# A change to a kernel

A Trainium2 kernel in Tile. Each change is traced through the code before it is run; then its result is given, and at the end why.

## The inputs

From the reference program:

~~~python
kernel_name = 'mk_xattn_ffn_d2_seqx_r4_1a9d7b'
~~~

The reference program's inputs, by name, type and shape:

~~~text
x: float32 [4, 512, 512]
ctx_1024: float32 [4, 512, 256]
L0_xattn_in_proj_w: float32 [512, 256]
L0_xattn_conv_w: float32 [512, 4]
L0_xattn_conv_b: float32 [512]
L0_xattn_x_proj_w: float32 [48, 512]
L0_xattn_dt_proj_w: float32 [512, 16]
L0_xattn_dt_proj_b: float32 [512]
L0_xattn_A_log: float32 [512, 16]
L0_xattn_D: float32 [512]
L0_ffn_gate_weight: float32 [64, 512]
L0_ffn_gate_up_proj: float32 [64, 384, 512]
L0_ffn_down_proj: float32 [64, 512, 192]
L0_ffn_similarity: float32 [64, 64]
L1_xattn_Wq: float32 [512, 2048]
L1_xattn_Wk: float32 [256, 2048]
L1_xattn_Wv: float32 [256, 2048]
L1_xattn_Wo: float32 [2048, 512]
L1_xattn_gq: float32 [128]
L1_xattn_gk: float32 [128]
L1_ffn_w1: float32 [2048, 512]
L1_ffn_w2: float32 [512, 2048]
~~~

## The kernel

This version passes the check below. Parts that the changes do not touch are left out, as marked.

~~~python
from contextlib import ExitStack
import concourse.bass as bass
import concourse.tile as tile
from concourse import mybir
from concourse._compat import with_exitstack
from concourse.masks import make_identity
F32 = mybir.dt.float32
F16 = mybir.dt.float16
BF16 = mybir.dt.bfloat16
F8 = mybir.dt.float8e4
I16 = mybir.dt.int16
I32 = mybir.dt.int32
# ... lines 13 to 16 left out
PSUM = bass.MemoryType.PSUM
DRAM = bass.MemoryType.DRAM
P = 128
B, S, DM = 4, 512, 512
NT = B * S // P
NC = DM // P
# ... lines 23 to 26 left out
E, TOPK, SEL, FI = 64, 8, 4, 192
# ... lines 28 to 30 left out
         (264, 40), (256, 46), (248, 54), (240, 58), (232, E))
THREE = 40
FIRST = 3
LESS = [(m - less, end) for (m, end), less in zip(ROOMS, [m for m, _ in ROOMS[1:]] + [0])]
ROOM = [next(m for m, end in ROOMS if i < end) for i in range(E)]
BASE = [2 * i + min(i, THREE) for i in range(E + 1)]
ROWS = [sum(ROOM[:i]) for i in range(E + 1)]
NB = BASE[E]
NOV = (B * S * TOPK - (ROOM[-1] - P + 1)) // P
# ... lines 40 to 45 stand in the diff
class Common:
    def __init__(self, tc, pool):
        nc = tc.nc
        self.tc, self.nc, self.pool = tc, nc, pool
        self.ident = pool.tile([P, P], F32, name="ident")
        make_identity(nc, self.ident)
        self.ones = pool.tile([P, P], F32, name="ones")
        nc.vector.memset(self.ones, 1.0)
        self.half = pool.tile([P, 1], F32, name="mhalf")
# ... lines 55 to 63 left out
def rsqrt(nc, pool, out, v, tag):
    shape = list(out.shape)
    r = pool.tile(shape, F32, name=f"rs_r_{tag}", tag=f"rs_r_{tag}")
    t = pool.tile(shape, F32, name=f"rs_t_{tag}", tag=f"rs_t_{tag}")
# ... lines 68 to 73 left out
def layernorm_stats(nc, pool, xs, tag):
    n = len(xs)
    mv = pool.tile([P, n, 2], F32, name=f"mv_{tag}", tag=f"mv_{tag}")
    for i, x in enumerate(xs):
# ... lines 78 to 85 left out
class Plan:
    def __init__(self):
        self.steps, self.count, self.now = [], 0, 0
    def at(self, time, f, *a):
        self.steps.append((time, self.count, f, a))
        self.count += 1
    def run(self):
        while self.steps:
            step = min(self.steps, key=lambda x: x[:2])
            self.steps.remove(step)
            self.now, _, f, a = step
            f(*a)
class Stats:
    def __init__(self, cm, x_all, pool, work):
        self.cm, self.x_all, self.work = cm, x_all, work
        self.all = [pool.tile([P, 2, 4], F32, name=f"s_all{i}") for i in range(NT // 2)]
# ... lines 102 to 114 left out
class Gate:
    W = E + SEL
    def __init__(self, cm, x_all, w, dr, const, work, rows, turned, psum, stats):
        self.cm, self.x_all, self.dr, self.stats = cm, x_all, dr, stats
        self.work, self.rows, self.turned, self.psum = work, rows, turned, psum
# ... lines 120 to 133 left out
    def turn(self, t):
        xn = self.s[t]
        pt = self.s[t] = self.turned.tile([P, NC, P], F32, name="g_pt", tag="pt")
        for c in range(NC):
            self.nc.tensor.transpose(pt[:, c, :], xn[:, c * P:(c + 1) * P], self.cm.ident)
    def take(self, t):
        if t % 2 == 0:
            self.s["xT"] = self.work.tile([P, NC, 2, P], F32, name="g_xT")
        self.nc.scalar.copy(self.s["xT"][:, :, t % 2, :], self.s.pop(t))
    def logits(self, t):
        nc, xT = self.nc, self.s.pop("xT")
# ... lines 145 to 177 left out
def ssm_phase(ctx, cm, x_all, w, kv, router_stats):
    tc, nc = cm.tc, cm.nc
    pool = {n: ctx.enter_context(tc.tile_pool(name=f"a_p{n}", bufs=n)) for n in (1, 2, 3, 4, 5)}
    cp = ctx.enter_context(tc.tile_pool(name="a_const", bufs=1))
    small = ctx.enter_context(tc.tile_pool(name="a_small", bufs=2))
    dp = ctx.enter_context(tc.tile_pool(name="a_dram", bufs=1, space=DRAM))
    ps = ctx.enter_context(tc.tile_pool(name="a_ps", bufs=1, space=PSUM))
    py = ctx.enter_context(tc.tile_pool(name="a_py", bufs=1, space=PSUM))
# ... lines 186 to 208 left out
    for n, shape in (("conv_w", [P, NC, DC]), ("conv_b", [P, NC]), ("D", [P, NC])):
# ... lines 210 to 215 left out
    for at, rows_ in ((slice(0, DR), slice(0, DR)), (slice(R // 2, R), slice(DR, DR + 2 * DS))):
# ... lines 217 to 257 left out
            nc.tensor.matmul(pin, winT[:, k, c * P:(c + 1) * P], s["ctx"][:, k, :],
                             start=k == 0, stop=k == KC - 1)
# ... lines 260 to 311 left out
    def rows(b, g):
        for name, row in (("bb", g * NG), ("cb", DS + g * NG)):
# ... lines 314 to 359 left out
        at = slice(kc * P, (kc + 1) * P)
        for k in range(KC):
            nc.tensor.matmul(pv, st[b]["ctx"][:, k, at], Wv[:, k, :], start=k == 0,
                             stop=k == KC - 1)
# ... lines 364 to 377 left out
    def decays(q, early=False):
# ... lines 379 to 413 left out
    def direct(b, c):
        st[b]["Du"] = pool[1].tile([P, S], F32, name="Du")
        nc.scalar.activation(st[b]["Du"], st[b]["u"][c], AF.Copy, scale=vecs["D"][:, c:c + 1])
    def gate(b, c):
        s = st[b]
        pg = ps.tile([P, NC, P], F32, name="pgz", tag="pa")
# ... lines 420 to 427 left out
        t = pool[1].tile([P, NC, P], F32, name="yg")
# ... lines 429 to 464 left out
    keys = Keys(cm, w, kv, cm.k_small, lambda n: pool[1].tile([P, S], F32, name=f"k_{n}"),
                lambda shape, name: ps.tile(shape, F32, name=name, tag=banks[name]),
# ... lines 467 to 470 left out
    def key_task(b, h, bank):
# ... lines 472 to 479 left out
        for j, (s, bank) in enumerate(((14, "pa"), (22, "pin"), (24, "pin"), (26, "pin"), (30, "pin"))):
# ... lines 481 to 518 left out
    for q, (b, c, i) in enumerate(seq):
# ... lines 520 to 530 left out
        if i == 1:
            direct(b, c)
# ... lines 533 to 553 left out
        elif q > 0 and not ahead_of:
# ... lines 555 to 569 left out
    for q in (len(seq), len(seq) + 1):
        for ends in (False, True):
            key_steps(q, ends)
    assert not key_plan
    result(B - 1, NC - 1)
def bmid(ap, n):
    return ap.unsqueeze(1).to_broadcast([ap.shape[0], n, ap.shape[1]])
@with_exitstack
def moe_phase(ctx, cm, x_all, w, kv, dr, router_stats, out):
    tc, nc = cm.tc, cm.nc
    order = ctx.enter_context(ExitStack())
    order.enter_context(tc.manual_schedule())
    ssm_phase(cm, x_all, w, kv, router_stats)
    keep = ctx.enter_context(tc.tile_pool(name="b_keep", bufs=1))
    dp = ctx.enter_context(tc.tile_pool(name="b_dram", bufs=1, space=DRAM))
    y_dram = dp.tile([ROWS[E], DM], F32, name="y_dram")
    z_dram = dp.tile([NOV * P, DM], F32, name="z_dram")
    r = dict(wk=keep.tile([P, NT, TOPK], F32, name="wk"),
             pos=keep.tile([P, NT, TOPK], I32, name="pos"),
             nov=keep.tile([E, 1], F32, name="nov"),
# ... lines 590 to 595 stand in the diff
        r["tok"] = more.tile([P, 3, E], I32, name="tok")
        r["widx"] = more.tile([P, E], I32, name="widx")
        keys = Keys(cm, w, kv, cm.k_small, None, None, None)
# ... lines 599 to 611 stand in the diff
    for t in range(NT):
        for k in range(TOPK):
            combine_slot(cm, gp, x_all, y_dram, wk, pos, t, k)
def combine_slot(cm, pool, x_all, y_dram, wk, pos, t, k):
    nc = cm.nc
    yg = gather(nc, pool, "yg", DM, y_dram[:, :], pos[:, t, k:k + 1])
    nc.vector.scalar_tensor_tensor(x_all[:, t, :], yg, wk[:, t, k:k + 1], x_all[:, t, :],
                                   ALU.mult, ALU.add)
@with_exitstack
def route(ctx, cm, x_all, w, dr, router_stats, r, more, late, keys, ex):
    tc, nc = cm.tc, cm.nc
    cp = ctx.enter_context(tc.tile_pool(name="r_const", bufs=1))
    p2 = ctx.enter_context(tc.tile_pool(name="r_p2", bufs=2))
    p3 = ctx.enter_context(tc.tile_pool(name="r_p3", bufs=3))
    ps = ctx.enter_context(tc.tile_pool(name="r_ps", bufs=1, space=PSUM))
    pt2 = ctx.enter_context(tc.tile_pool(name="r_pt", bufs=2, space=PSUM))
# ... lines 628 to 630 left out
    LOW, SL = 11, TOPK
    HALF = NT // 2
    c = {}
    def small_psum(shape, dtype=F32):
        return ps.tile(shape, dtype, name="psmall")
    def iota(shape, name, pattern, mult=0, dtype=I32, long=False):
        t = late.tile(shape, dtype, name=name, tag="hq") if long else cp.tile(shape, dtype, name=name)
        gp.iota(t, pattern=pattern, base=0, channel_multiplier=mult)
        return t
    def cast(t, name, dtype=F32):
        f = c[name] = cp.tile(list(t.shape), dtype, name=name)
# ... lines 642 to 652 left out
    def made(name, shape, pattern, mult=0, dtype=F32):
        casts.append((iota(shape, f"{name}_i", pattern, mult, long=name == "bias"), name, dtype))
    def before():
# ... lines 656 to 658 left out
        casts.append((t, "before", F16))
# ... lines 660 to 667 left out
    router = Gate(cm, x_all, w, dr, cp, p2, p3, pt2, pl1, router_stats)
    nc.sync.dma_start(sim, w["similarity"])
    k_ctx = cp.tile([P, CTX // P, S], F32, name="k_ctx")
    left = [(1, h) for h in list(range(H // 2, H)) + list(range(5, H // 2))]
    left += [(b, h) for b in (2, 3) for h in range(5, H // 2)]
    banks = dict(pk="k", kpss="k")
# ... lines 674 to 678 left out
    ctx = {1: k_ctx}
# ... lines 680 to 682 left out
    kTs = []
    def key_row(n):
        if n == "sq":
            return cp.tile([P, S], F32, name="k_sq")
        if not kTs:
            t = late.tile([P, 2, S], F32, name="k_kT", tag="hq")
# ... lines 689 to 691 left out
    keys.row = key_row
    keys.psum = lambda shape, name: pl1.tile(shape, F32, name=name, tag=banks[name])
    keys.ctx = lambda b: (ctx[b], 0)
# ... lines 695 to 777 left out
        at = slice(h * HALF, (h + 1) * HALF)
# ... lines 779 to 785 left out
        at = slice(h * HALF, (h + 1) * HALF)
        v = p2.tile([P, HALF, TOPK], I32, name="v")
        vec.tensor_scalar(v, top[:, at, :], -1.0, None, ALU.add)
        for out, op, by in ((col, ALU.arith_shift_right, 7), (lin, ALU.bitwise_and, P - 1)):
# ... lines 790 to 805 left out
    def tokens(t):
        if t == 0:
            c["list"] = pt2.tile([P, 3 * E], F32, name="plist", tag="pt")
# ... lines 809 to 816 left out
    def places():
# ... lines 818 to 823 left out
        ks = cp.tile([E, E], F32, name="keys")
# ... lines 825 to 828 left out
        c["at"] = cp.tile([E, E], F16, name="at")
        vec.tensor_scalar(c["at"], c["e"][0:E, :], place, None, ALU.is_equal)
    def weight_rows():
        pp = small_psum([P, E])
        pe.matmul(pp, c["lanes"], c["at"], start=True, stop=True)
        rows = cp.tile([P, E], F32, name="rows")
# ... lines 835 to 875 left out
    for t in range(0, NT, 2):
# ... lines 877 to 887 left out
        if 2 <= t <= 14:
            some_key(kpss="k")
            keys.evict()
# ... lines 891 to 898 left out
        elif casts:
            cast(*casts.pop(0))
    keys.squares()
    keys.take()
    counts(NT - 2)
    assert not casts
    def key_ends():
        keys.squares()
        keys.take()
    def two_keys():
        some_key("g_pl")
        key_ends()
        keys.evict()
    T = 0
    plan.at(T + 0.6, some_key)
    plan.at(T + 0.6, keys.evict)
    plan.at(T + 0.7, mapping)
    plan.at(T + 0.8, two_keys)
    plan.at(T + 4.8, key_ends)
# ... lines 918 to 926 left out
    plan.at(U - 0.3, keys.evict)
    plan.at(U - 0.2, two_keys)
    plan.at(U + 0.1, key_ends)
    for t in (4, 7, 10, 13):
        plan.at(U + 1.8 * t + 3.1, some_key)
        plan.at(U + 1.8 * t + 3.1, keys.evict)
        plan.at(U + 1.8 * (t + 1) + 3.1, key_ends)
    plan.at(U + 5, places)
    plan.at(U + 6, weight_rows)
    plan.at(U + 7, ex.load_weights, 0)
    plan.at(U + 7, ex.load_weights, 1)
# ... lines 938 to 940 left out
    plan.at(U + 1.8 * NT + 4, to_places)
    for f in (some_key, keys.evict, two_keys, key_ends):
        plan.at(U + 1.8 * NT + 5, f)
    plan.run()
    assert not left
class Keys:
    KC = CTX // P
    KB = S // P
    def __init__(self, cm, w, kv, small, row, psum, ctx, direct=None):
# ... lines 950 to 955 stand in the diff
        for h in range(h0, h1, HG):
            cols = slice(h * HD, min(h + HG, h1) * HD)
            (queue or self.nc.sync).dma_start(t[:, :, cols.start - h0 * HD:cols.stop - h0 * HD],
                                   self.w["Wk"][:, cols].rearrange("(k p) e -> p k e", p=P))
        for h in range(h0, h1):
            self.wk[h] = t[:, :, (h - h0) * HD:(h - h0 + 1) * HD]
    def task(self, b, h):
        ctx, at = self.ctx(b)
        pk = self.psum([HD, S], "pk")
        for k in range(self.KC):
            self.nc.tensor.matmul(pk, self.wk[h][:, k, :], ctx[:, k, at:at + S], start=k == 0,
                                  stop=k == self.KC - 1)
        self.pk = b, h, pk
    def evict(self):
        if self.pk is None:
            return
        b, h, pk = self.pk
# ... lines 973 to 979 stand in the diff
            return
        i, sq = self.sq
        pss = self.psum([P, self.KB], "kpss")
        for j in range(self.KB):
            self.nc.tensor.matmul(pss[:, j:j + 1], sq[:, j * P:(j + 1) * P], self.cm.ones[:, 0:1],
                                  start=True, stop=True)
        self.sq, self.pss = None, (i, pss)
    def take(self):
        if self.pss is None:
            return
        i, pss = self.pss
        if self.direct is None:
            ms = self.small.tile([P, self.KB], F32, name="k_ms")
        else:
            ms, self.direct = self.direct[:, 0:self.KB], self.direct[:, self.KB:]
        self.nc.scalar.activation(ms, pss, AF.Copy, bias=EPS, scale=1.0 / HD)
        if self.direct is None:
            self.nc.sync.dma_start(self.kv["ms"][:, i * self.KB:(i + 1) * self.KB], ms)
        self.pss = None
def gather(nc, pool, name, width, table, index):
    n = index.shape[0]
    t = pool.tile([P, width], F32, name=name)
    nc.gpsimd.indirect_dma_start(out=t[0:n, :], out_offset=None, in_=table,
                                 in_offset=bass.IndirectOffsetOnAxis(ap=index, axis=0))
    return t
class Expert:
    def __init__(self, cm, wp, sp, yp, ps, pg, po, w, xn_dram):
        self.cm, self.nc = cm, cm.nc
        self.wp, self.sp, self.yp, self.ps, self.pg, self.po = wp, sp, yp, ps, pg, po
# ... lines 1009 to 1014 left out
    def load_rows(self, s, toks, n=None):
        s["n"] = n or [t.shape[0] for t in toks]
        s["xg"] = [gather(self.nc, self.wp, f"xg{min(j, 1)}", DM, self.xn_dram[:, :], t)
                   for j, t in enumerate(toks)]
    def load_weights(self, s, widx):
        nc = self.nc
        s["wg"] = gather(nc, self.wp, "wg", NC * 2 * FI, self.w["gate_up"], widx).rearrange(
            "p (c f) -> p c f", c=NC)
        s["wd"] = gather(nc, self.wp, "wd", 2 * DM, self.w["down"], widx).rearrange(
            "p (j h) -> p j h", j=2)
    def turn_x(self, s, j):
# ... lines 1026 to 1028 left out
        if j == 0:
            s["xT"] = self.sp.tile([P, NC, 3 * P], F32, name="xT")
        n = s["n"][j]
        pt = self.ps.tile([P, NC, P], F32, name="pt")
        for c in range(NC):
            nc.tensor.transpose(pt[:, c, 0:n], s["xg"][j][0:n, c * P:(c + 1) * P],
                                self.cm.ident[0:n, 0:n])
        out = s["xT"][:, :, j * P:j * P + n]
        (nc.vector.tensor_copy if j == 1 else nc.scalar.copy)(out, pt[:, :, 0:n])
# ... lines 1038 to 1050 left out
        at = slice(j * P, j * P + n)
        nc.vector.tensor_copy(out[:, 1, :, at], t[:, NC:, 0:n])
        nc.scalar.copy(out[:, 0, :, at], t[:, 0:NC, 0:n])
    def gate_up(self, s, m):
        nc, n = self.nc, sum(s["n"])
        if m == 0:
            s["pg"] = []
            s["sg"] = self.sp.tile([P, 2, 3 * P], F32, name="sg")
            s["h"] = self.sp.tile([P, 2, 3 * P], F32, name="h")
        pgs, sg, h = s["pg"], s["sg"], s["h"]
        pg = self.pg.tile([P, 3 * P], F32, name="pg")
        for c in range(NC):
            nc.tensor.matmul(pg[:, 0:n], s["wg"][:, c, m * P:(m + 1) * P], s["xT"][:, c, 0:n],
                             start=c == 0, stop=c == NC - 1)
        pgs.append(pg)
        if m == 0:
            nc.scalar.activation(sg[:, 0, 0:n], pg[:, 0:n], AF.Silu)
        elif m == 1:
            nc.scalar.activation(sg[FL:, 1, 0:n], pg[0:FL, 0:n], AF.Silu)
            nc.vector.tensor_tensor(h[FL:, 1, 0:n], sg[FL:, 1, 0:n], pg[FL:, 0:n], ALU.mult)
        else:
            nc.vector.tensor_tensor(h[:, 0, 0:n], sg[:, 0, 0:n], pg[:, 0:n], ALU.mult)
            nc.scalar.copy(h[0:FL, 1, 0:n], h[FL:, 1, 0:n])
    def down(self, s, outs):
        nc, n, h, wd, W = self.nc, s["n"], s["h"], s["wd"], DM // 2
        rows = [slice(j * P, j * P + m) for j, m in enumerate(n)]
        halves = slice(0, FL), slice(FL, P)
        narrow = len(n) == 3 and n[2] <= P // 2
        wide = n[:2] if narrow else n
        pos = [self.po.tile([P, DM], F32, name="po") for _ in n]
        for j, m in enumerate(wide):
            nc.tensor.matmul(pos[j][0:m, :], h[:, 0, rows[j]], wd[:, 0, :], start=True, stop=False)
        if narrow:
            parts = [(pos[2][i * FL:i * FL + n[2], 0:W], slice(i * W, (i + 1) * W))
                     for i in range(2)]
            for out, at in parts:
                nc.tensor.matmul(out, h[:, 0, rows[2]], wd[:, 0, at], start=True, stop=False)
            for (out, at), half in zip(parts, halves):
                nc.tensor.matmul(out, h[half, 1, rows[2]], wd[half, 1, at], start=False, stop=True)
        for j, m in enumerate(wide):
            half = halves[j % 2]
            nc.tensor.matmul(pos[j][0:m, :], h[half, 1, rows[j]], wd[half, 1, :], start=False,
                             stop=True)
        for j, (m, out) in enumerate(zip(n, outs)):
            yo = self.yp.tile([P, DM], F32, name="yo")
# ... lines 1096 to 1101 left out
            else:
                (nc.scalar.copy if j == 1 else nc.vector.tensor_copy)(yo[0:m, :], pos[j][0:m, :])
                nc.sync.dma_start(out, yo[0:m, :])
class Experts:
    def __init__(self, cm, w, dr, y_dram, r, wp):
        self.cm, self.w, self.dr, self.y_dram, self.r, self.wp = cm, w, dr, y_dram, r, wp
        self.st = [{} for _ in range(E)]
        self.ex = Expert(cm, wp, None, None, None, None, None, w, dr["xn"])
    def load_weights(self, i):
        if i < E:
            self.ex.load_weights(self.st[i], self.r["widx"][:, i:i + 1])
    def load_rows(self, i):
        if i < E:
            n = [min(P, ROOM[i] - j * P) for j in range(BASE[i + 1] - BASE[i])]
            self.ex.load_rows(self.st[i], [
                self.r["tok"][0:m if j < len(n) - 1 else -(-m // 16) * 16, j, i:i + 1]
                for j, m in enumerate(n)], n)
# ... lines 1119 to 1128 stand in the diff
        ex.yp = ctx.enter_context(tc.tile_pool(name="e_y", bufs=3))
        ex.ps = ctx.enter_context(tc.tile_pool(name="e_ps", bufs=2, space=PSUM))
        ex.pg = ctx.enter_context(tc.tile_pool(name="e_pg", bufs=3, space=PSUM))
        ex.po = ctx.enter_context(tc.tile_pool(name="e_po", bufs=3, space=PSUM))
        ex.tp = ctx.enter_context(tc.tile_pool(name="e_xt", bufs=1))
        tp = ctx.enter_context(tc.tile_pool(name="e_t", bufs=2))
        ctx_k = late_contexts(keys, self.w, late)
        slots, norms = slot_tasks(cm, self.dr, kv, self.r, more, ex.ps)
        halves = tern.tasks(tp, ex.ps)
        tasks = [f for pair in zip(slots, halves) for f in pair]
# ... lines 1139 to 1145 stand in the diff
        for i in range(E + 2):
            self.load_rows(i + 2)
            self.load_weights(i + 2)
            for m in range(3):
                if 1 <= i <= E:
                    ex.gate_up(st[i - 1], m)
                if m == 0 and held:
                    held.pop()()
                if i < E and (i < FIRST or m < len(st[i]["n"]) - 1):
                    ex.turn_x(st[i], m)
            self.last(i, ex.join_last)
            self.last(i + 1, ex.turn_last)
            if i >= 2:
                ends = list(range(ROWS[i - 2], ROWS[i - 1], P)) + [ROWS[i - 1]]
                ex.down(st[i - 2], [self.y_dram[r0:r1, :] for r0, r1 in zip(ends, ends[1:])])
                while tasks and not held and done < (i - 1) * many / QUOTA:
                    left = tasks.pop(0)()
# ... lines 1163 to 1168 stand in the diff
    ctx = {}
    for b, tag in ((2, "Th"), (3, "hq")):
        ctx[b] = late.tile([P, CTX // P, S], F32, name="k_ctx", tag=tag)
        keys.nc.sync.dma_start(ctx[b], w["ctxT"][:, b * S:(b + 1) * S].rearrange(
            "(k p) s -> p k s", p=P))
    return ctx
def slot_tasks(cm, dr, kv, r, pool, ps):
    nc = cm.nc
    vec, gp, act, pe = nc.vector, nc.gpsimd, nc.scalar, nc.tensor
# ... lines 1178 to 1182 left out
    top = pool.tile([P, NT, TOPK], F32, name="slot_top")
    def rooms():
        place, room, nov = r["place"], r["room"], r["nov"]
        t = pool.tile([E, 1], F32, name="s_t")
        for n, (less, end) in enumerate(LESS):
            out = room if n == 0 else t
            vec.tensor_scalar(out, place, float(end), float(less), ALU.is_lt, ALU.mult)
# ... lines 1190 to 1195 left out
        first = c["first"] = pool.tile([E, 1], F32, name="s_first")
        for n, (less, end) in enumerate(LESS):
            out = first if n == 0 else t
            vec.tensor_scalar(out, place, float(end), float(less), ALU.min, ALU.mult)
            if n > 0:
                vec.tensor_tensor(first, first, t, ALU.add)
# ... lines 1202 to 1207 left out
        vec.tensor_tensor(first, first, e, ALU.subtract)
    def many():
        pp = ps.tile([1, 1], F32, name="pmany", tag="pt")
        pe.matmul(pp, r["nov"], cm.ones[0:E, 0:1], start=True, stop=True)
        vec.tensor_copy(r["many"], pp)
    def row(name):
        d = pool.tile([E, E], F32, name="s_diag")
        vec.tensor_scalar(d, cm.ident[0:E, 0:E], c[name], None, ALU.mult)
        def left():
            pp = ps.tile([P, E], F32, name="prow", tag="pt")
            pe.matmul(pp, cm.ones[0:E, :], d, start=True, stop=True)
            c[name] = pool.tile([P, E], F32, name=f"s_{name}_row")
            vec.tensor_copy(c[name], pp)
        return left
    def load():
        nc.sync.dma_start(wt, dr["z"][:, :, 0, 0:E].rearrange("t p e -> p t e"))
    def weigh(n):
        if n == 0:
            vec.tensor_tensor(wt, wt, r["m48"][:, :, 0, :], ALU.mult)
        elif n == 1:
# ... lines 1228 to 1232 left out
    def remap(q):
        at = slice(q * NC, (q + 1) * NC)
        pt = ps.tile([E, NC, P], F32, name="pwT", tag="pt")
# ... lines 1236 to 1239 left out
        def left():
# ... lines 1241 to 1251 left out
            vec.tensor_tensor(codes, codes, bmid(c["first"], NT), ALU.add)
# ... lines 1253 to 1264 left out
            vec.tensor_reduce(r["wk"][:, :, k:k + 1], tmp, AX.X, ALU.add)
# ... lines 1266 to 1268 left out
        vec.tensor_tensor(r["wk"], r["wk"], f, ALU.mult)
        vec.tensor_scalar(f, top, -1.0, 0.0, ALU.add, ALU.max)
        vec.tensor_copy(r["pos"], f)
    KB = S // P
    late = {b * H + h for b, h in KEYS_LATE}
# ... lines 1274 to 1280 left out
    def key_norms(step):
# ... lines 1282 to 1290 left out
        else:
            a0, a1 = (step - 2) * P, min((step - 1) * P, n)
            pt = ps.tile([P, P], F32, name="kpt", tag="pt")
            pe.transpose(pt[0:a1 - a0, :], c["rk"][:, a0:a1], cm.ident)
            rows = pool.tile([P, P], F32, name="krows")
# ... lines 1296 to 1310 left out
def rest(ctx, cm, x_all, w, xn_dram, z_dram, r, many):
    tc, nc = cm.tc, cm.nc
    vec, gp = nc.vector, nc.gpsimd
    cp = ctx.enter_context(tc.tile_pool(name="o_const", bufs=1))
    p2 = ctx.enter_context(tc.tile_pool(name="o_p2", bufs=2))
    shape = [P, NT, TOPK]
    def iota(shape, name, pattern, mult=0, dtype=F32):
# ... lines 1318 to 1330 left out
    with tc.tile_pool(name="o_ps", bufs=1, space=PSUM) as ps:
        ends = []
# ... lines 1333 to 1359 left out
        ef, inner, over, wo, row = (cp.tile(shape, F32, name=f"o_{n}")
# ... lines 1361 to 1382 left out
        pos = cp.tile(shape, I32, name="o_pos")
# ... lines 1384 to 1387 left out
        for name, op, by in (("blk", ALU.arith_shift_right, 7), ("lin", ALU.bitwise_and, P - 1)):
# ... lines 1389 to 1408 left out
        rows = cp.tile([P, NOV], F32, name="o_rows")
# ... lines 1410 to 1416 left out
    wp = ctx.enter_context(tc.tile_pool(name="o_w", bufs=1))
    ps = ctx.enter_context(tc.tile_pool(name="o_eps", bufs=1, space=PSUM))
    pg = ctx.enter_context(tc.tile_pool(name="o_pg", bufs=3, space=PSUM))
    ex = Expert(cm, wp, wp, wp, ps, pg, ps, w, xn_dram)
    with tc.For_i(0, many, 1) as i:
        at = wp.tile([P, 2], I32, name="o_at")
        vec.tensor_copy(at[:, 0:1], tok[:, bass.ds(i, 1)])
        vec.tensor_copy(at[:, 1:2], widx[:, bass.ds(i, 1)])
        s = ex.load(at[:, 1:2], [at[:, 0:1]])
        ex.turn_x(s, 0)
        for m in range(3):
            ex.gate_up(s, m)
        ex.down(s, [z_dram[bass.ds(i * P, P), :]])
    combine(cm, x_all, z_dram, wo, pos)
class Ternary:
    def __init__(self, cm, keep, w):
        self.cm, self.w = cm, w
        self.out = [keep.tile([P, NC * DH], F8, name=f"w{n}") for n in (1, 2)]
        self.mean = [keep.tile([P, 1], F32, name=f"wmean{n}") for n in (1, 2)]
        self.identb = keep.tile([P, P], BF16, name="identb")
        self.part = [keep.tile([P, 2 * NC], F32, name=f"part{n}") for n in (1, 2)]
        self.ws = [keep.tile([P, 1], F32, name=f"ws{n}") for n in (1, 2)]
    def tasks(self, pool, ps):
        cm, nc = self.cm, self.cm.nc
        L = NC * DH // (2 * NC)
        def load(n, c):
# ... lines 1443 to 1446 left out
            else:
                k = L // DM
# ... lines 1449 to 1452 left out
        loads = [(n, c) for n in range(2) for _ in range(2) for c in range(2 * NC)]
        ready = []
        def fetch():
            if loads:
                ready.append(load(*loads.pop(0)))
        def add(n, c):
            nc.vector.tensor_reduce(self.part[n][:, c:c + 1], ready.pop(0), AX.X, ALU.add,
                                    apply_absolute_value=True)
            fetch()
        def mean(n):
            one = pool.tile([P, 1], F32, name="wone")
            nc.vector.tensor_reduce(one, self.part[n], AX.X, ALU.add)
            def left():
                pm = ps.tile([P, 1], F32, name="pm", tag="pt")
                nc.tensor.matmul(pm, cm.ones, one, start=True, stop=True)
                nc.vector.tensor_scalar(self.mean[n], pm, 1.0 / (DM * DH), EPS, ALU.mult, ALU.max)
                nc.vector.reciprocal(self.ws[n], self.mean[n])
            return left
        def round_(n, c):
# ... lines 1472 to 1475 left out
                                 saturate=False)
            fetch()
        nc.vector.tensor_copy(self.identb, cm.ident)
        calls = [(fetch,), (fetch,)]
        for n in range(2):
            calls += [(add, n, c) for c in range(2 * NC)] + [(mean, n)]
            calls += [(round_, n, c) for c in range(2 * NC)]
        return [lambda f=f, a=a: f(*a) for f, *a in calls]
def quantize(nc, out, t, scale):
# ... lines 1485 to 1491 stand in the diff
    pmm = ctx.enter_context(tc.tile_pool(name="c_pmm", bufs=3, space=PSUM))
    psc = ctx.enter_context(tc.tile_pool(name="c_psc", bufs=2, space=PSUM))
    ptr = ctx.enter_context(tc.tile_pool(name="c_ptr", bufs=2, space=PSUM))
    pav = ctx.enter_context(tc.tile_pool(name="c_pav", bufs=1, space=PSUM))
    W4 = HG * HD
    KB = S // P
    NG4 = H // HG
    half = pool[1].tile([P, HG], F32, name="half")
    nc.vector.memset(half, -0.5)
    groups = [(b, g) for b in range(B) for g in range(NG4)]
# ... lines 1502 to 1508 stand in the diff
            t, k = rows.pop(0)
            yg = pool[4].tile([P, DM], F32, name="yg") if into is None else into
            nc.gpsimd.indirect_dma_start(
                out=yg, out_offset=None, in_=y_dram[:, :],
                in_offset=bass.IndirectOffsetOnAxis(ap=pos[:, t, k:k + 1], axis=0))
            ygs.append((yg, t, k))
    def add(n):
        for _ in range(n):
            yg, t, k = ygs.pop(0)
            nc.vector.scalar_tensor_tensor(x_all[:, t, :], yg, wk[:, t, k:k + 1], x_all[:, t, :],
                                           ALU.mult, ALU.add)
    def stats(t, name):
        sts = small.tile([P, 6], F32, name=f"st_{name}")
        nc.vector.bn_stats(sts, x_all[:, t, :])
# ... lines 1523 to 1529 left out
    def normed(t, name):
        mv, rstd = st.pop((name, t))
        xn = st[name, t] = pool[1].tile([P, DM], F32, name=f"xn_{name}")
        nc.vector.tensor_scalar(xn, x_all[:, t, :], mv[:, 0:1], rstd, ALU.subtract, ALU.mult)
        return xn
    def turn_x(t):
        xn = st.pop(("c", t))
        pt = ptr.tile([P, NC, P], F32, name="pt")
        for c in range(NC):
            nc.tensor.transpose(pt[:, c, :], xn[:, c * P:(c + 1) * P], cm.ident)
        xnTs[t] = pool[4].tile([P, NC, P], F32, name="xnT")
        nc.scalar.copy(xnTs[t], pt)
    def load_q(j, c0=0, c1=NC):
# ... lines 1543 to 1549 left out
    def load_o(b, g, h0=0, h1=HG):
        s = st[b, g]
        if h0 == 0:
            s["Wo"] = pool[2].tile([P, HG, DM], F32, name="Wo")
        nc.sync.dma_start(s["Wo"][:, h0:h1, :],
                          w["Wo"][g * W4 + h0 * P:g * W4 + h1 * P, :].rearrange(
                              "(h p) e -> p h e", p=P))
    def load_kv(n):
        if n < len(heads):
            b, g, h = heads[n]
            kT = pool[3].tile([HD, S], F32, name="kT")
            nc.sync.dma_start(kT, kv["k"][b, g * HG + h])
            rk = pool[2].tile([HD, S], F32, name="rk")
            first = (b * H + g * HG + h) * KB
            r = kv["r"][first:first + KB, :].rearrange("n p -> (n p)")
            nc.sync.dma_start(rk, r.unsqueeze(0).to_broadcast([HD, S]))
            vs[n] = pool[4].tile([P, KB, HD], F32, name="v")
            nc.sync.dma_start(vs[n], kv["v"][b, g, :, :, h * HD:(h + 1) * HD])
            ks[n] = kT, rk
    def norm_k(n, by=nc.gpsimd):
        if n < len(heads):
            kT, rk = ks[n]
            by.tensor_tensor(kT, kT, rk, ALU.mult)
            ks[n] = kT
    def queries(b, g, i):
# ... lines 1575 to 1579 left out
        sq = pool[1].tile([P, HG, HD], F32, name="sq")
        nc.scalar.activation(sq, pq, AF.Square)
        s["q"] = pq, sq
    def norm_q(b, g):
        pq, sq = st[b, g]["q"]
        ms = small.tile([P, HG], F32, name="qms")
# ... lines 1586 to 1594 left out
    def turn_q(b, g, i):
# ... lines 1596 to 1599 left out
        pt = ptr.tile([P, HG, P], F32, name="pqt", tag="pt")
# ... lines 1601 to 1613 left out
        es[n, i] = e, tot
# ... lines 1615 to 1623 left out
    def split(n, i):
        e, _ = es.pop((n, i))
# ... lines 1626 to 1636 left out
        at = slice(i * P, (i + 1) * P)
# ... lines 1638 to 1641 left out
            eTs[n] = pool[1].tile([P, KB, S], F32, name="eT")
# ... lines 1643 to 1651 left out
    def turn(n, i):
        if n not in eTs:
            eTs[n] = pool[1].tile([P, KB, S], F32, name="eT")
        e, _ = es.pop((n, i))
        pt = ptr.tile([P, KB, P], F32, name="pet", tag="pt")
# ... lines 1657 to 1659 left out
    def values(n):
        po = pav.tile([HD, S], F32, name="po")
        eT, v = eTs.pop(n), vs.pop(n)
# ... lines 1663 to 1670 left out
            nc.tensor.matmul(px, oTs[j * HG + h][:, i * P:(i + 1) * P], st[b, g]["Wo"][:, h, :],
                             start=h == 0, stop=h == HG - 1)
# ... lines 1673 to 1689 left out
    def turn_b(qT, q, n, name, by_dma):
# ... lines 1691 to 1693 left out
        pt = ptr.tile([P, n, P], BF16, name=f"pt{name}", tag="pt")
# ... lines 1695 to 1707 left out
    def ffn_xT(t):
        de, xq = ff.pop(t)
        xT = pool[1].tile([P, NC, P], BF16, name="Tx")
        turn_b(xT, xq, NC, "x", t < NT - NC)
        ff[t] = de, xT
    def ffn_up(t, half):
        if half == 0:
            de, xT = ff.pop(t)
# ... lines 1716 to 1720 left out
        de, xT = ff["up", t]
# ... lines 1722 to 1741 left out
        at = slice(n * CH, (n + 1) * CH)
# ... lines 1743 to 1763 left out
    def put(where, u, f, *a):
        where.setdefault(u, []).append((f, *a))
    last = len(groups) - 1
    for n, (b, g, h) in enumerate(heads):
        j = n // HG
        u = n * KB
        if j < last and j > 0:
# ... lines 1771 to 1774 left out
            if h < HG - 1:
# ... lines 1776 to 1779 left out
        if j < last and j > 0 and h == HG - 1:
            put(front, u + 4, turn_q, *groups[j + 1], h)
        if j > 0:
            put(back, u + 5, take_projected, j - 1, h)
        if j > 0:
            put(back, u, load_q, j + 2, h, h + 1)
            put(back, u + 1, load_o, b, g, h, h + 1)
        put(back, u + 3, load_kv, n + 3)
        put(back, u + 3, norm_k, n + 2)
        at = n % H
        if b + 1 < B:
            for k in range(3):
                if 0 <= 3 * (at - 2) + k < NC * TOPK:
                    put(back, u + k, add, 1)
            for k in range(3):
                if 0 <= 3 * (at - 1) + k < NC * TOPK:
                    put(back, u + (0, 1, 3)[k], fetch, 1)
            if at >= 11 and at < 15:
                t = (b + 1) * NC + at - 11
                put(back, u + 1, stats, t, "c")
                put(back, u + 3, normed, t, "c")
                put(front, u + 4, turn_x, t)
        if b > 0 and h == 1:
# ... lines 1803 to 1809 left out
            for k, at in enumerate((8, 9, 12, 12)):
                put(back, u + at, ffn_max, t, k)
            put(back, u + 12, ffn_h, t)
            for k in range(4):
                put(back, u + 13 + k // 2, ffn_hq, t, k)
            put(front, u + 14, ffn_hT, t, 0)
            put(front, u + 15, ffn_hT, t, 1)
            put(front, u + 15, ffn_down, t, 0)
            put(front, u + 19, ffn_down, t, 1)
            put(back, u + 20, ffn_y, t)
            put(back, u + 20, store, t)
    def do(where, u):
# ... lines 1822 to 1828 stand in the diff
        return pool[7].tile([P, S], F32, name=f"k_{n}", tag="oT")
    def key_bank(shape, name):
        if name == "kpss":
# ... lines 1832 to 1871 stand in the diff
        later(at, turn_x, i)
        later(at + 0.5, key_task)
        later(at + 2.2, queries, 0, 0, i)
        later(at + 5.6, key_ends)
        later(at + 6.4, norm_q, 0, 0)
        later(at + 6.5, queries, 0, 1, i)
        later(at + 8.5, scale_q, 0, 0)
        later(at + 10, turn_q, 0, 0, i)
        later(at + 10.4, key_task)
        later(at + 10.8, norm_q, 0, 1)
# ... lines 1882 to 1894 stand in the diff
    def last_norms():
        rsqrt(nc, small, ms, ms, "late")
    def last_keys():
        pr = ptr.tile([n_ms, P], F32, name="pkr", tag="pt")
        nc.tensor.transpose(pr, ms, cm.ident)
        rows = pool[1].tile([n_ms, P], F32, name="k_rows", tag="xn_d")
        nc.scalar.copy(rows, pr)
        for b in (2, 3):
            at = (b * H + first) * KB
            nc.sync.dma_start(kv["r"][at:at + n_ms // 2, :],
                              rows[(b - 2) * n_ms // 2:(b - 1) * n_ms // 2, :])
    for *_, f, a in sorted(steps, key=lambda x: x[:2]):
        f(*a)
    assert not left
    load_q(2)
    load_o(0, 0)
    load_kv(3)
    put(back, KB * 3 + 4, last_norms)
    put(back, KB * 5 + 4, last_keys)
    for u in range(KB, len(heads) * KB + 2):
# ... lines 1915 to 1919 left out
        before, landed = divmod(u - 2, KB), divmod(u - 3, KB)
        behind = i == 1 and n < len(heads) - HG
# ... lines 1922 to 1943 left out
    def first(i):
# ... lines 1945 to 2014 left out
def whole(ctx, tc, io):
    nc = tc.nc
    keep = ctx.enter_context(tc.tile_pool(name="keep", bufs=1))
    x_all = keep.tile([P, NT, DM], F32, name="x_all")
    cm = Common(tc, keep)
    dp = ctx.enter_context(tc.tile_pool(name="kv", bufs=1, space=DRAM))
    kv = dict(v=dp.tile([B, H // HG, P, S // P, HG * HD], F32, name="v_dram"),
              k=dp.tile([B, H, HD, S], F32, name="k_dram"),
              ms=dp.tile([P, B * H * (S // P)], F32, name="ms_dram"),
# ... lines 2024 to 2026 left out
    cm.k_small = ctx.enter_context(tc.tile_pool(name="k_small", bufs=2))
    stats = Stats(cm, x_all, keep, cm.k_small)
    moe_phase(cm, x_all, io, kv, dr, stats, io["out"])
def kernel(**inputs):
# ... lines 2031 to 2033 left out
    def get(name):
        return np.asarray(inputs[name])
# ... lines 2036 to 2076 left out
~~~

## The check

Each version is built for the chip and then run in the instruction-level simulator with its race detector on. The run must end, and the outputs must be finite and agree with the reference within bounds. A version can fail by a data race, a semaphore race, a deadlock, NaN or inf, wrong values, a read of memory that it has not written, or a refusal by the build. The simulator fills memory that was never written with NaN and refuses most reads of bytes that still belong to an earlier tile. Tile gives a tile its slot at its first write; tiles of one tag take their slots in the order in which the code first writes them, while other ready work may be reordered; a deadlock over slots is found when the kernel is built.

## Change 1, to the kernel above

~~~diff
--- before.py
+++ after.py
@@ -40,6 +40,11 @@
 H, HD = 16, 128
 HG = 4
 KEYS_LATE = [(b, h) for b in (2, 3) for h in range(8, H)]
+FIRST_KEYS = 7
+EARLY = {E - 2: [(0, 7), (0, 6), (0, 5), (0, 4)],
+         E - 1: [(1, 7), (1, 6), (1, 5), (1, 4), (0, 3)],
+         E: [(1, 3), (0, 2), (1, 2), (2, 7), (2, 6), (2, 5)],
+         E + 1: [(0, 1), (1, 1), (2, 4), (2, 3), (0, 0), (1, 0)]}
 DH = 2048
 RESET = 1e30
 MAGIC = 12582912.0
@@ -590,6 +595,7 @@
              room=keep.tile([E, 1], F32, name="room"),
              many=keep.tile([1, 1], I32, name="many"))
     tern = Ternary(cm, keep, w)
+    ms = keep.tile([P, len(KEYS_LATE) * (S // P)], F32, name="k_ms")
     late = ctx.enter_context(tc.tile_pool(name="b_late", bufs=1))
     with ExitStack() as es:
         more = es.enter_context(tc.tile_pool(name="b_more", bufs=1))
@@ -599,13 +605,13 @@
         with tc.tile_pool(name="e_w", bufs=4) as wp:
             ex = Experts(cm, w, dr, y_dram, r, wp)
             route(cm, x_all, w, dr, router_stats, r, more, late, keys, ex)
-            ctx_k = ex.run(tern, more, late, keys, kv)
+            ctx_k = ex.run(tern, more, late, keys, kv, x_all, ms)
         order.close()
         many = nc.values_load(r["many"][0:1, 0:1], min_val=0, max_val=NOV)
         with tc.If(many > 0):
             rest(cm, x_all, w, dr["xn"], z_dram, r, many)
     with tc.manual_schedule():
-        attend(cm, x_all, w, kv, y_dram, r["wk"], r["pos"], tern, late, ctx_k, keys.wk, out)
+        attend(cm, x_all, w, kv, y_dram, r["wk"], r["pos"], tern, late, ctx_k, keys.wk, ms, out)
 @with_exitstack
 def combine(ctx, cm, x_all, y_dram, wk, pos):
     gp = ctx.enter_context(cm.tc.tile_pool(name="b_comb", bufs=8))
@@ -950,6 +956,7 @@
         self.cm, self.nc, self.w, self.kv = cm, cm.nc, w, kv
         self.small, self.row, self.psum, self.ctx, self.direct = small, row, psum, ctx, direct
         self.wk = {}
+        self.queue = self.nc.sync
         self.pk = self.sq = self.pss = None
     def load(self, h0, h1, pool, tag, queue=None):
         t = pool.tile([P, self.KC, (h1 - h0) * HD], F32, name="k_w", tag=tag)
@@ -973,7 +980,7 @@
         sq, kT = self.row("sq"), self.row("kT")
         self.nc.scalar.activation(sq, pk, AF.Square)
         self.nc.scalar.activation(kT, pk, AF.Copy, scale=self.cm.gkq)
-        self.nc.sync.dma_start(self.kv["k"][b, h], kT)
+        self.queue.dma_start(self.kv["k"][b, h], kT)
         self.pk, self.sq = None, (b * H + h, sq)
     def squares(self):
         if self.sq is None:
@@ -1119,10 +1126,47 @@
     def last(self, i, f):
         if FIRST <= i < E:
             f(self.st[i])
-    def run(self, tern, more, late, keys, kv):
+    def run(self, tern, more, late, keys, kv, x_all, ms):
         with ExitStack() as es:
-            return self.run_in(es, tern, more, late, keys, kv)
-    def run_in(self, ctx, tern, more, late, keys, kv):
+            return self.run_in(es, tern, more, late, keys, kv, x_all, ms)
+    def early_rows(self, i):
+        r, ygs = self.r, []
+        for n, (t, k) in enumerate(EARLY.get(i, ())):
+            yg = gather(self.cm.nc, self.wp, f"xg{n % 2}", DM, self.y_dram[0:ROWS[E - k], :],
+                        r["pos"][:, t, k:k + 1])
+            ygs.append((yg, t, k))
+        return ygs
+    def add_rows(self, ygs, x_all):
+        for yg, t, k in ygs:
+            self.cm.nc.vector.scalar_tensor_tensor(
+                x_all[:, t, :], yg, self.r["wk"][:, t, k:k + 1], x_all[:, t, :], ALU.mult, ALU.add)
+    def first_keys(self, keys, kv, ctx_k, ms):
+        cm, ex = self.cm, self.ex
+        kTs = []
+        def row(n):
+            if n == "sq":
+                t = ex.sp.tile([P, 2, 3 * P], F32, name="k_sq", tag="sg")
+                return t.rearrange("p a s -> p (a s)")[:, 0:S]
+            if not kTs:
+                t = ex.sp.tile([P, NC, 3 * P], F32, name="k_kT", tag="xT").rearrange(
+                    "p c s -> p (c s)")
+                kTs.extend(t[:, j * S:(j + 1) * S] for j in range(3))
+            return kTs.pop(0)
+        def bank(shape, name):
+            return (ex.ps if name == "kpss" else ex.pg).tile(
+                shape, F32, name=name, tag="pt" if name == "kpss" else "pg")
+        first = Keys(cm, self.w, kv, cm.k_small, row, bank, lambda b: (ctx_k[b], 0),
+                     direct=ms[:, 0:FIRST_KEYS * Keys.KB])
+        first.queue = cm.nc.scalar
+        first.wk = keys.wk
+        for b, h in KEYS_LATE[:FIRST_KEYS]:
+            first.task(b, h)
+            first.squares()
+            first.evict()
+            first.take()
+        first.squares()
+        first.take()
+    def run_in(self, ctx, tern, more, late, keys, kv, x_all, ms):
         cm, ex, st = self.cm, self.ex, self.st
         tc = cm.tc
         ex.sp = ctx.enter_context(tc.tile_pool(name="e_s", bufs=2))
@@ -1139,7 +1183,7 @@
         tasks += slots[len(halves):] + halves[len(slots):] + norms
         many = len(tasks)
         done = 0
-        held = []
+        held, ygs = [], []
         QUOTA = 54
         self.load_rows(0)
         self.load_rows(1)
@@ -1163,6 +1207,14 @@
                     done += 1
                     if left is not None:
                         held.append(left)
+            if i == E + 1:
+                self.add_rows(ygs, x_all)
+                ygs = self.early_rows(i)
+                self.first_keys(keys, kv, ctx_k, ms)
+            elif i > E - 3:
+                self.add_rows(ygs, x_all)
+                ygs = self.early_rows(i)
+        self.add_rows(ygs, x_all)
         assert not tasks and not held
         return ctx_k
 def late_contexts(keys, w, late):
@@ -1485,7 +1537,7 @@
     nc.vector.tensor_scalar(t, t, scale, MAGIC, ALU.mult, ALU.add)
     nc.gpsimd.tensor_scalar(out, t, -MAGIC, 1.0, ALU.add, ALU.mult)
 @with_exitstack
-def attend(ctx, cm, x_all, w, kv, y_dram, wk, pos, tern, late, ctx_k, wk_k, out):
+def attend(ctx, cm, x_all, w, kv, y_dram, wk, pos, tern, late, ctx_k, wk_k, ms, out):
     tc, nc = cm.tc, cm.nc
     pool = {n: ctx.enter_context(tc.tile_pool(name=f"c_p{n}", bufs=n)) for n in (1, 2, 3, 4, 7)}
     small = ctx.enter_context(tc.tile_pool(name="c_small", bufs=3))
@@ -1502,7 +1554,8 @@
     heads = [(b, g, h) for b, g in groups for h in range(HG)]
     xnTs, st = {}, {}
     ks, vs, eTs, oTs, es = {}, {}, {}, {}, {}
-    rows = [(t, k) for t in range(NT) for k in range(TOPK)]
+    early = [tk for i in EARLY for tk in EARLY[i]]
+    rows = [(t, k) for t in range(NT) for k in range(TOPK) if (t, k) not in early]
     ygs = []
     def fetch(n, into=None):
         for _ in range(n):
@@ -1822,7 +1875,6 @@
         for f, *a in where.pop(u, []):
             f(*a)
     n_ms = len(KEYS_LATE) * KB
-    ms = pool[1].tile([P, n_ms], F32, name="k_ms")
     def key_row(n):
         if n == "sq":
             return pool[2].tile([P, S], F32, name="k_sq", tag="planes")
@@ -1832,40 +1884,30 @@
             return pav.tile(shape, F32, name=name, tag="po")
         return psc.tile(shape, F32, name=name, tag="psc")
     keys = Keys(cm, w, kv, small, key_row, key_bank,
-                lambda b: (ctx_k[b], 0), direct=ms)
+                lambda b: (ctx_k[b], 0), direct=ms[:, FIRST_KEYS * KB:])
     keys.wk = wk_k
     first = KEYS_LATE[0][1]
     steps = []
     def later(time, f, *a):
         steps.append((time, len(steps), f, a))
-    START, GAP, FLIGHT = 3.0, 1.35, 6.0
-    FRONT, WINDOW = 21.0, 14.5
-    wide = [pool[1].tile([P, KB, S], F32, name="yg_first", tag="eT")]
-    wide += [pool[2].tile([P, HG, DM], F32, name="yg_more", tag="Wo") for _ in range(2)]
+    GAP, FLIGHT = 1.35, 6.0
+    FRONT, WINDOW = 3.5, 14.5
+    wide = [pool[2].tile([P, HG, DM], F32, name="yg_more", tag="Wo") for _ in range(2)]
     places = [t[:, k] for t in wide for k in range(KB)]
-    for n in range(NC * TOPK):
-        at = n % 16 - KB
-        if n >= 16 and 0 <= at < KB:
-            at = -1
-        later(START + n * GAP, fetch, 1, places[at] if at >= 0 else None)
-        later(START + n * GAP + FLIGHT, add, 1)
-    left = list(KEYS_LATE)
+    ends = {}
+    for n, (t, k) in enumerate([tk for tk in rows if tk[0] < NC]):
+        later(n * GAP, fetch, 1, places[n] if n < len(places) else None)
+        ends[t] = n * GAP + FLIGHT
+        later(ends[t], add, 1)
+    left = list(KEYS_LATE[FIRST_KEYS:])
     def key_task():
         keys.task(*left.pop(0))
         keys.evict()
     def key_ends():
         keys.squares()
         keys.take()
-    def some_keys():
-        keys.task(*left.pop(0))
-        keys.squares()
-        keys.evict()
-        keys.take()
-    for i in range(H // 2):
-        later(2.6 * i, some_keys)
-    later(FRONT + 0.4, key_ends)
     for i in range(NC):
-        end = START + ((i + 1) * TOPK - 1) * GAP + FLIGHT
+        end = ends.get(i, 0)
         later(end + 0.1, stats, i, "c")
         later(end + 2.3, normed, i, "c")
         at = FRONT + i * WINDOW
@@ -1882,13 +1924,15 @@
         later(at + 12.1, scores, 0, i)
         later(at + 12.9, scale_q, 0, 1)
         later(at + 13, key_ends)
-        later(at + 14, turn_q, 0, 1, i)
+        later(at + 15.05, turn_q, 0, 1, i)
         if i < KB - 1:
             later(at + 14.7, weights, 0, i)
         if i < KB - 2:
             later(at + 15, turn, 0, i)
-    for f, n, time in ((load_q, 0, 9.5), (load_kv, 0, 14.5), (load_q, 1, 17.5), (load_kv, 1, 44),
-                       (load_kv, 2, 50)):
+    later(FRONT + 3 * WINDOW + 15.1, key_task)
+    later(FRONT + 3 * WINDOW + 17, key_ends)
+    for f, n, time in ((load_q, 0, 0), (load_kv, 0, 3.5), (load_q, 1, 3), (load_kv, 1, 30),
+                       (load_kv, 2, 36)):
         later(time, f, n)
     for n in range(3):
         later(FRONT + (0, 2.5, 3.2)[n] * WINDOW + 9, norm_k, n, nc.vector)
~~~

### Trace

1. The diff in order.
 - Constants: `FIRST_KEYS = 7` and the `EARLY` table for iterations 62 to 65.
 - `ms` [128, 64] moves to `keep`; it is passed to `ex.run` and `attend`.
 - `Keys.queue` selects the queue of the k store.
 - `early_rows` and `add_rows` gather rows of `y_dram` into tags `xg0`/`xg1` of `wp` (bufs 4) and add into `x_all`.
 - `first_keys` uses `sg`, `xT` of `e_s` (bufs 2) and PSUM tags `pg`, `pt`.
 - `run_in` calls these at the tail.
 - `attend`: early rows leave `rows`; the `eT` staging tile goes; the fetch, add, `stats` and `normed` times change; FRONT drops from 21 to 3.5; one more `key_task`; `turn_q(0,1,i)` moves to 15.05; the loads move.

2. Early rows against the DRAM writes. At i = 62, `ex.down(st[i - 2]` has written experts 0 to 60, and the gathers have k = 7..4 with bounds ROWS[57] to ROWS[60], all written. At i = 63, k = 3 reads up to ROWS[61], experts 0 to 60, with 61 written. At i = 64, k = 2 reads up to ROWS[62]. At i = 65, k = 0 reads up to ROWS[64], with expert 63 just written. The bound of the k = 0 gathers includes the last stores, and the dependency goes through the tile `y_dram`. Whether the k-th place is always below E - k depends on the sort in left-out lines.

3. Do the `xg` slots cycle? For `xg0` the order is e60, e61, e62, e63, y1, y2 (i = 62), y3..y5 (i = 63). y1 and y2 replace e60 and e61, already turned. y3 replaces e62; y4 replaces e63, turned earlier in iteration 63; y5 replaces y1, which `self.add_rows(ygs, x_all)` consumes just before. At most three per tag are outstanding later, with four slots. No cycle.

4. `first_keys`: the seven heads are (2,8) to (2,14). `pk` [128,512] F32 is 2 KiB, one bank, in tag `pg`. `kpss` goes in `pt`. The sum is still 2 + 3 + 3 = 8 banks. `sq` is 512 of 768 columns of an `sg` tile, and a tile is read by `squares` one head later, so two slots suffice. `kT` is three slices of 512 in 1536 columns; three tiles for seven heads, the third waiting only for stores already issued. `direct` is ms[:, 0:28], seven takes of 4 columns, ending in an empty slice as the 16th take did before.

5. Is all of `ms` written before `last_norms`? Seven heads cover columns 0 to 27. In `attend`, `left` holds 9; `key_task` is issued at `at+0.5` and `at+10.4` for four i, plus one at FRONT + 3·14.5 + 15.1, so 9. Columns 28 to 63 are filled, and `assert not left` holds.

6. Rows left for t < 4. `EARLY` has 4 + 5 + 6 + 6 = 21 entries: all 8 of t = 0, all 8 of t = 1, and k = 7..3 of t = 2. Left are (2,0..2) and (3,0..7), 11 rows. Eight go into `places` (2 tiles of 4), three into `pool[4]`. Adds at n·1.35 + 6 follow their fetches in FIFO order. `load_o` takes `Wo` only after the steps. This closes.

7. The new times of `normed`. `ends` holds only t = 2 (n = 2: 2.7 + 6 = 8.7) and t = 3 (n = 10: 13.5 + 6 = 19.5). `end = ends.get(i, 0)` gives 0 for i = 0 and 1. So `normed` stands at 2.3, 2.3, 11.0 and 21.8, and `turn_x` at FRONT + 14.5·i: 3.5, 18, 32.5, 47.

8. How many xn tiles may live? The line is `xn = st[name, t] = pool[1].tile([P, DM], F32, name=f"xn_{name}")`: tag `xn_c`, one slot. The reader is `nc.tensor.transpose(pt[:, c, :], xn[:, c * P:(c + 1) * P], cm.ident)` in `turn_x(t)`. Before the change the order was normed 20.75, turn 21, normed 31.55, turn 35.5, normed 42.35, turn 50, normed 53.15: each turned before the next write. Now `normed(1)` is written at 2.3 before `turn_x(0)` at 3.5, and `normed(2)` at 11.0 before `turn_x(1)` at 18.

9. Does another engine's progress break the wait? For `normed(1)` perhaps: PE can reach `turn_x(0)` without VectorE, if the slot wait may look to a later line. Take `normed(2)` at 11.0. It is a VectorE write waiting for the slot of xn(1), which `turn_x(1)` on PE at 18 releases. Behind `normed(2)` on VectorE, whose queue the Trainium skill's PSUM page calls strict FIFO, stands `norm_k(0, nc.vector)` at 3.5 + 9 = 12.5, with `by.tensor_tensor(kT, kT, rk, ALU.mult)`. On PE, `scores(0, 0)` at 15.6 stands before `turn_x(1)` at 18; its body is left out, but the steps give it that key head. The Trainium skill's TensorE page keeps matmuls in program order. So PE waits for the VectorE key scaling, that waits behind `normed(2)`, and that waits for PE.

10. Could reordering save it? `attend` runs under `with tc.manual_schedule():` and the steps are emitted sorted by time, so the written order is the engine order. The same shape recurs: `normed(3)` at 21.8 against `turn_x(2)` at 32.5, with norm and score work of i = 1 between them.

11. The other moves: `load_q` 0 and 1 at 0 and 3 precede `queries` at 5.7 and 10; `load_kv` at 3.5, 30, 36 precede `norm_k` at 12.5, 48.75, 58.9. `turn_q(0,1,i)` at 15.05 falls at the next i's 0.55, before its `queries`. The extra `key_task` evicts its `psc` tile at once. Nothing is found here.

12. Weighing: the tail work in the expert phase has its slots and bytes accounted for. The single `xn_c` slot is asked for again before its reader is issued, on every schedule that keeps the written order, and the cycle in step 9 does not depend on timing. The forecast is a deadlock over slots, found when the kernel is built.

Verdict before the run: it deadlocks (chance of passing: 5 in 100).

### Result

The version deadlocked.

~~~text
DeadlockException: Deadlock detected!
Tile xn_c_12754 (needed by I-12755, InstTensorScalarPtr from kernel.py::1586) is waiting for a slot of tag 'xn_c' (without tag= or offset=, a tile's tag is its name) of pool 'c_p1' (bufs=1); all of that tag's slots are held by xn_c_12670.
If the tiles on a line above must be live at the same time, raise bufs= for their tag or give some of them another tag.
  line 2117, in kernel: with tile.TileContext(nc) as tc:
~~~

## Trying a fix

Steps 7 to 10 found this fault: the message's tag `xn_c` of pool `c_p1` (bufs=1) is step 8's single slot, and xn_c_12754 waits on xn_c_12670. A repair must place each `normed(i)` after `turn_x(i - 1)`; moving `end` does so without more space.

~~~diff
--- before.py
+++ after.py
@@ -1908,5 +1908,5 @@
         keys.take()
     for i in range(NC):
-        end = ends.get(i, 0)
+        end = max(ends.get(i, 0), FRONT + (i - 1) * WINDOW)
         later(end + 0.1, stats, i, "c")
         later(end + 2.3, normed, i, "c")
~~~

`end` becomes 0, 3.5, 18 and 32.5, so `normed` stands at 2.3, 5.8, 20.3 and 34.8, each after the preceding `turn_x` and before its own at 3.5, 18, 32.5 and 47. The last adds, at 8.7 and 19.5, still precede `stats`. No tile is added. The remaining risk is a fault that the build had not reached, such as the early gathers or the moved `turn_q`, whose body is left out; a pass is likelier. Chance of passing: 77 in 100.

The patched version passed the check.

The pass confirms that the order over `xn_c` was the fault and that no second fault shows in the check; the patched version was not run on a chip. The patch cures it. "A repair must place each `normed(i)` after `turn_x(i - 1)`" is too strong: the message also offers more slots or another tag, whose space is not shown, and a write may stand before the old tile's read where that read waits for nothing placed behind the write. Changing `end` delays `stats` too; changing only the `normed` line would leave `stats` early.

## Why change 1 failed

The deciding rule, from the code and the message, is one slot per tag with `bufs=1`, under an order that `manual_schedule` keeps: a new tile's write waits for the old tile's last read, so that read may not depend on work placed behind the write. Before the change the adds of each t ended late enough that the writes at 31.55, 42.35 and 53.15 followed the turns at 21, 35.5 and 50.

On a chip. The build stops while the instructions are being ordered, so no program exists and nothing reaches a chip.

The trace in hindsight. Steps 7 to 9 decided it: the recounted times, the single `xn_c` slot, and the choice of `normed(2)` against `turn_x(1)`. Step 9 left `normed(1)` open with "perhaps", and the message does not name the pair of steps, so that choice stays likely. The numbers of the two tiles lie 84 apart, while `normed(0)` and `normed(1)` are adjacent steps at 2.3 with one instruction each, which speaks against that pair. The link from `norm_k(0)` to PE through `scores(0, 0)` rests on a left-out body, as step 9 says. Step 10 took the written order as the engine order; the reported deadlock fits that. The pass of the patched version shows that the check meets no other fault of the change, the place bound left open in step 2 included, for the inputs it ran.

To carry over. When step times in a hand-ordered schedule are pulled forward for a producer whose tag has one slot, list every write and the previous tile's last read by time. Where a write comes before that read, check that the read does not wait, through any engine's order, for work placed behind the write; putting the write after the read is enough.
